# A change to a kernel

A Trainium2 kernel in raw Bass. Each change is traced through the code before it is run; then its result is given, and at the end why.

## The inputs

The reference program's inputs, by name, type and shape:

~~~text
L0_attn_x: float32 [8, 512, 128]
L0_attn_gamma: float32 [128]
L0_attn_beta: float32 [128]
L0_attn_w_ih: float32 [768, 128]
L0_attn_w_hh: float32 [768, 256]
L0_attn_b_ih: float32 [768]
L0_attn_b_hh: float32 [768]
L0_attn_w_out: float32 [128, 256]
L0_attn_b_out: float32 [128]
L0_ffn_gate_W: float32 [8, 128]
L0_ffn_gate_b: float32 [8]
L0_ffn_wi_W: float32 [512, 128]
L0_ffn_wi_b: float32 [512]
L0_ffn_wo_W: float32 [128, 512]
L0_ffn_wo_b: float32 [128]
L0_ffn_lora_A: float32 [8, 4, 128]
L0_ffn_lora_B: float32 [8, 512, 4]
L1_attn_W_in: float32 [1040, 128]
L1_attn_b_in: float32 [1040]
L1_attn_in_ln_w: float32 [128]
L1_attn_in_ln_b: float32 [128]
L1_attn_W_out: float32 [128, 256]
L1_attn_out_ln_w: float32 [128]
L1_attn_out_ln_b: float32 [128]
L1_attn_smear_factor: float32 [16]
L1_attn_log_scale: float32 [16]
L1_ffn_w_gate: int32 [384, 128]
L1_ffn_w_up: int32 [384, 128]
L1_ffn_w_down: int32 [128, 384]
~~~

## The kernel

This version passes the check below. Parts that the changes do not touch are left out, as marked.

~~~python
from contextlib import ExitStack
import concourse.bass as bass
from concourse import mybir
F32 = mybir.dt.float32
BF16 = mybir.dt.bfloat16
FP16 = mybir.dt.float16
I32 = mybir.dt.int32
U32 = mybir.dt.uint32
ALU = mybir.AluOpType
ACT = mybir.ActivationFunctionType
AX = mybir.AxisListType
P = 128
B, S, D = 8, 512, 128
NT = S // P
H = 256
HC = H // P
F, E, R = 512, 8, 4
FC = F // P
HEADS, DH = 16, 16
DE = HEADS * DH
# ... lines 21 to 23 left out
NEG_BIG = -1e10
U = 4
NSTEP = HC * B
GS = P // B
NG = S // GS
class Signal:
    def __init__(self, sem, per=1, credit=0):
        self.sem, self.per, self.credit = sem, per, credit
    def value(self, eng, b, k=None):
        v = b * self.per + (self.credit + (self.per if k is None else k))
        return v if isinstance(v, int) else eng.snap(v)
    def before(self, eng, b):
        return self.value(eng, b, 0)
def build(nc, x_d, gamma_d, beta_d, w_ih_d, w_hh_d, b_ih_d, b_hh_d, w_out_d, b_out_d,
# ... lines 38 to 40 left out
    top = ExitStack()
    with top:
        def sb(ctx, name, shape, dt=F32):
            return ctx.enter_context(nc.sbuf_tensor(name, shape, dt))
        X = sb(top, "X", [P, NT * B, D])
        by_sequence = X[:, :, :].rearrange("p (t b) d -> p t b d", b=B)
        MV = sb(top, "MV", [P, B * NT, 2])
        RR = sb(top, "RR", [P, B * NT])
        half = sb(top, "half", [P, B * NT])
        eps = sb(top, "eps", [P, NT])
        ident = sb(top, "ident", [P, P])
        identb = sb(top, "identb", [P, P], BF16)
        identh = sb(top, "identh", [P, P], FP16)
        winT = sb(top, "winT", [P, 4 * DE + HEADS])
# ... lines 55 to 64 left out
        bqk = sb(top, "bqk", [P, 4])
        ilw = sb(top, "ilw", [P, 1])
        ilb = sb(top, "ilb", [P, 1])
# ... lines 68 to 70 left out
        bvpy = sb(top, "bvpy", [P, 2 * DE + HEADS])
        olw = sb(top, "olw", [P, D])
        olb = sb(top, "olb", [P, D])
        iota_e = sb(top, "iota_e", [P, E, R])
        hs8 = sb(top, "hs8", [8, 6])
        qsc = sb(top, "qsc", [P, 6])
# ... lines 77 to 86 stand in the diff
        def x_moments(dve, s_t, m, st, mv, kept):
            with dve.Fori(0, NT) as k:
                for b in range(B):
                    dve.bn_stats(s_t[:, b, :], X[:, bass.ds(dve.snap(k * B + b), 1), :].rearrange("p o d -> p (o d)")).then_inc(st.sem, 1)
# ... lines 91 to 95 left out
        def by_sequences(first, last):
            return lambda x: x.rearrange("p (t b) -> p t b", b=B)[:, :, first:last]
        def token_scales(pool, tmp, step, view, done=0):
            var, tmp, rr, power = view(MV[:, :, 1]), view(tmp[:, :]), view(RR[:, :]), view(half[:, :])
            pool.tensor_scalar(tmp, var, 1.0 + EPS, EPS * EPS, ALU.mult, ALU.add).then_inc(step, 1)
            pool.wait_ge(step, done + 1)
            pool.tensor_tensor(rr, tmp, power, ALU.pow).then_inc(step, 1)
# ... lines 103 to 115 left out
        XM = sb(gru_scope, "XM", [P, NG + 2, D])
# ... lines 117 to 142 left out
        loads_x = signal("loads_x", 16)
        loads_f = signal("loads_second_layer")
        loads_late = signal("loads_late")
# ... lines 146 to 149 left out
        ctx = ExitStack()
        with ctx:
# ... lines 152 to 215 left out
            def _(pool):
# ... lines 217 to 226 left out
                pool.affine_select(out=ident[:, :], in_=ident[:, :], compare_op=ALU.not_equal, fill=1.0, base=0,
                                   pattern=[[-1, P]], channel_multiplier=1).then_inc(consts.sem, 1)
                pool.affine_select(out=sel8[:, :], in_=sel8[:, :], compare_op=ALU.is_ge, fill=0.0, base=0,
                                   pattern=[[1, P]], channel_multiplier=-DH).then_inc(consts.sem, 1)
                pool.wait_ge(consts.sem, 10)
                pool.tensor_copy(identb[:, :], ident[:, :]).then_inc(consts.sem, 1)
                pool.affine_select(out=sel8[:, :], in_=sel8[:, :], compare_op=ALU.is_ge, fill=0.0, base=DH - 1,
                                   pattern=[[-1, P]], channel_multiplier=DH).then_inc(consts.sem, 1)
                pool.memset(brow[:, :], 0.0).then_inc(consts.sem, 1)
# ... lines 236 to 241 stand in the diff
                pe.wait_ge(loads_hh.sem, 16)
                for bank, chunks in enumerate(([(c, 0) for c in range(4)], [(c, 1) for c in range(4)],
                                               [(4, 0), (5, 0), (4, 1), (5, 1)])):
                    for i, (c, kc) in enumerate(chunks):
# ... lines 246 to 300 left out
            def _(dve):
# ... lines 302 to 355 left out
                dve.tensor_tensor(BP[:, :, 2], BR[:, :], BP[:, :, 1], ALU.subtract).then_inc(bias_v.sem, 1)
                dve.wait_ge(high_w.sem, 1)
                dve.scalar_tensor_tensor(flat(W2), flat(whhT), S_gru, flat(W1), ALU.mult, ALU.subtract).then_inc(low_w.sem, 1)
                dve.wait_ge(high_w.sem, 2)
# ... lines 360 to 366 stand in the diff
        ctx = ExitStack()
        with ctx:
# ... lines 369 to 373 left out
            HR = sb(ctx, "HR", [P, 2, NSTEP])
# ... lines 375 to 384 left out
            pZ = PS[:, 2:4, :]
            pN = PS[:, 4:6, :]
# ... lines 387 to 394 stand in the diff
            y_hi = Signal(y_high.sem, 1, 1)
# ... lines 396 to 402 stand in the diff
            hexp = Signal(kept_a.sem, 1, 2)
            hv = Signal(reduced.sem, 1, 4)
            hv_ps = Signal(high_w.sem, 1, 2)
            wsc = Signal(sc_v.sem, 1, 8)
# ... lines 407 to 495 left out
                def value(v):
                    return v if isinstance(v, int) else eng.snap(v)
# ... lines 498 to 544 left out
            def _(sp):
# ... lines 546 to 564 left out
                sp.dma_start(hs8[:, 0:2], smear_d.rearrange("(c h) -> h c", c=2),
                             allow_slow_non_contiguous=True).then_inc(loads_late.sem, 16)
                sp.dma_start(hs8[:, 2:4], log_scale_d.rearrange("(c h) -> h c", c=2),
                             allow_slow_non_contiguous=True).then_inc(loads_late.sem, 16)
                sp.wait_ge(loads_x.sem, loads_x.before(sp, GS))
# ... lines 570 to 584 stand in the diff
                    _, m, r_t, r_s = sets[i]
                    pool.wait_ge(mv[i].sem, mv[i].value(pool, u))
                    pool.tensor_tensor(r_t[:, :], m[:, 1:2], eps[:, 0:1], ALU.add).then_inc(rs[i].sem, 1)
# ... lines 588 to 622 left out
                def product(gate, p, k, state, mc, kc, W, part):
                    bank, g = gates[gate]
                    w = (HC * g + mc) * P
                    at = (mc * U + k) * B
                    return pe.matmul(bank[:, p, at:at + B], W[:, kc, w:w + P], state[:, part, kc, :],
                                     start=False, stop=True, skip_group_check=True)
# ... lines 629 to 1127 left out
        KM, KF = 99, 102
        NG4 = HEADS // 4
        STACK_DMAS = 13
        SINGLES, PAIRS, ALL4 = ((0,), (1,), (2,), (3,)), ((0, 1), (2, 3)), ((0, 1, 2, 3),)
        ITEMS = (SINGLES, SINGLES, PAIRS, ALL4)
        FIRST = (0, 4, 8, 10, 11)
        NI = FIRST[-1]
        SLOTS = NI * NG4
        ctx = ExitStack()
        with ctx:
# ... lines 1138 to 1140 left out
            QS = sb(ctx, "QS", [P, 2, HEADS, S], BF16)
            KS = sb(ctx, "KS", [P, 2, HEADS, S], BF16)
            VV = sb(ctx, "VV", [P, 2, NT, HEADS, 32])
            SP = sb(ctx, "SP", [P, 2, NT, DE])
            PT = sb(ctx, "PT", [P, 2, 4, S])
            XN = sb(ctx, "XN", [P, NT, D])
            XT = sb(ctx, "XT", [P, 2, S])
            QF = sb(ctx, "QF", [P, 2, S])
            KF_ = sb(ctx, "KF_", [P, 2, S])
            KK = sb(ctx, "KK", [P, 2, S])
            PQ = sb(ctx, "PQ", [P, 2, 3, S], BF16)
            PK = sb(ctx, "PK", [P, 2, 3, S], BF16)
            RES = sb(ctx, "RES", [P, S])
            YB = sb(ctx, "YB", [P, NT, HEADS])
            SG = sb(ctx, "SG", [P, NT, HEADS])
            PR = sb(ctx, "PR", [P, NT, HEADS])
# ... lines 1157 to 1163 stand in the diff
            QA = sb(ctx, "QA", [P, NT, 4, 32], BF16)
            OT = sb(ctx, "OT", [P, S])
# ... lines 1166 to 1171 left out
            rta = sb(ctx, "rta", [P, B * NT])
            sets = []
# ... lines 1174 to 1183 stand in the diff
            p_x = PS[:, 0:2, :]
            p_e = PS[:, 2:4, :]
            p_o = PS[:, 4, :]
            p_m = PS[:, 5, :]
            p_a = PS[:, 6, :]
            p_b = PS[:, 7, :]
# ... lines 1190 to 1196 stand in the diff
            aaggr = signal("att_x_aggr", NT)
            arst = signal("att_rstd_steps", 2)
            xn = signal("xn_ready", NT)
            xnT_ps = signal("xnT_ps")
            xnT = signal("xnT_ready")
            y_ps = signal("y_ps")
            yb = signal("yb_ready")
            th = signal("gate_tanh_ready")
            sg = signal("gate_sigmoid_ready")
            qk_ps = signal("qk_ps", 4)
# ... lines 1207 to 1213 stand in the diff
            sp_ = signal("silu_ready", NT)
            pos_ps = signal("pos_ps")
            ka = signal("ka_ready", 5)
            kaT_ps = signal("kaT_ps")
            kaT = signal("kaT_ready")
            q_out = signal("q_parts_to_dram", 16 * 2)
            k_out = signal("k_parts_to_dram", 16 * 2)
# ... lines 1221 to 1277 left out
            dt = signal("downT_kept")
            out_ps = signal("down_ps")
# ... lines 1280 to 1303 stand in the diff
                            (None if before is None else (before, 1 - p, g + NG4)) if g < 0 else
                            (None if after is None else (after, 1 - p, g - NG4)))
# ... lines 1306 to 1333 left out
            def _(sp):
                def project(b, p):
                    at = slice(b, b + 1) if isinstance(b, int) else bass.ds(b, 1)
                    one = lambda ap: ap.rearrange("o a n -> (o a) n") if len(ap.shape) == 3 else ap.rearrange("o s a n -> (o s) a n")
# ... lines 1338 to 1344 stand in the diff
                    sp.dma_start(one(ad[at]), KAT[:, :]).then_inc(a_out.sem, 16)
                    if not (isinstance(b, int) and b < 2):
                        sp.wait_ge(e_ps.sem, sp.snap(b * (NI * NG4) - NI * NG4))
                    sp.wait_ge(q_out.sem, q_out.value(sp, b))
# ... lines 1349 to 1355 stand in the diff
                    sp.dma_start(KS[96:KF, p, :, :], one(ad[at]).rearrange("(h r) n -> r h n", r=6)).then_inc(stack_in[p].sem, 16)
# ... lines 1357 to 1366 stand in the diff
                        project(sp.snap(q * 2 + p), p)
                for b in range(B):
                    sp.wait_ge(x4.sem, b + 1)
                    sp.dma_start(out_d[b].rearrange("(t p) d -> p t d", p=P), by_sequence[:, :, b, :]).then_inc(stored.sem, 16)
                sp.wait_ge(stored.sem, 16 * B)
# ... lines 1372 to 1398 stand in the diff
                    pool.wait_ge(arst.sem, arst.value(pool, b))
# ... lines 1400 to 1422 stand in the diff
                    if i == 24 and b + 1 < B:
                        scales(b + 1)
                def nothing(*_):
                    pass
                def scale(b, i):
# ... lines 1428 to 1462 left out
                def f_add(b):
                    x = by_sequence[:, :, b, :]
                    pool.wait_ge(f_n1.sem, NT * (b + 1))
                    pool.tensor_tensor(x, x, FN[:, b % 2, :, :], ALU.add).then_inc(x4.sem, 1)
# ... lines 1467 to 1473 stand in the diff
                        output(*last, 10)
                    if i == 2:
                        output(*last, 32)
# ... lines 1477 to 1489 left out
            def _(pe):
                def project_qk(b, p, i):
                    first = isinstance(b, int) and b == 0
                    if i == 3:
                        if not first:
                            pe.wait_ge(sp_.sem, 3 if isinstance(b, int) and b == 1 else sp_.value(pe, b, -5))
                        pe.wait_ge(xn.sem, xn.value(pe, b))
                        for t in range(NT):
                            last = pe.transpose(p_b[:, t * P:(t + 1) * P], XN[:, t, :], ident[:, :])
                        last.then_inc(xnT_ps.sem, 1)
                    if i == 6:
                        if not first:
                            pe.wait_ge(sp_.sem, 4 if isinstance(b, int) and b == 1 else sp_.value(pe, b, -4))
                        pe.wait_ge(xnT.sem, xnT.value(pe, b))
                        p_y = p_a[:, 0:NT * HEADS].rearrange("p (t h) -> p t h", t=NT)
                        for t in range(NT):
                            last = pe.matmul(p_y[:, t, :], XT[:, p, t * P:(t + 1) * P], winT[:, 4 * DE:], start=True, stop=True)
                        last.then_inc(y_ps.sem, 1)
                    for c in {6: (0,), 8: (1,), 9: (2,), 10: (3,)}.get(i, ()):
                        if c == 1:
                            pe.wait_ge(yb.sem, yb.value(pe, b))
                        if c >= 2:
                            pe.wait_ge(qk.sem, qk.value(pe, b, c - 1))
                        pe.matmul(PS[:, 7 - c % 2, :], winT[:, c * P:(c + 1) * P], XT[:, p, :],
# ... lines 1514 to 1521 stand in the diff
                        for k in range(t + 1):
                            last = pe.matmul(p_p[:, t, :], (tri if k == t else ones)[:, :], SG[:, k, :],
                                             start=(k == 0), stop=(k == t))
                        if t == NT - 1:
                            last.then_inc(pos_ps.sem, 1)
                    if i == 21:
                        pe.wait_ge(qk.sem, qk.value(pe, b))
                        pe.wait_ge(ka.sem, ka.value(pe, b))
                        p_k = p_a.bitcast(BF16)[0:HEADS * 6, 0:S]
# ... lines 1531 to 1536 stand in the diff
                            if b == 0:
                                pe.wait_ge(bv.sem, 8)
                            if before is None:
# ... lines 1540 to 1581 left out
                def rows_of_maxima(b, p, g, k, in_use):
                    if k == 7:
# ... lines 1584 to 1586 left out
                        for t in range(NT):
# ... lines 1588 to 1596 stand in the diff
                    max_item(b, p, g, it, n)
# ... lines 1598 to 1680 left out
                def turn_out(b):
# ... lines 1682 to 1686 left out
                    for t in range(NT):
                        last = pe.transpose(p_out(b)[:, t * P:(t + 1) * P], DT[:, t * P:(t + 1) * P], ident[:, :])
                    last.then_inc(out_ps.sem, 1)
                def beside_last(i):
# ... lines 1691 to 1697 stand in the diff
                    if i < B:
# ... lines 1699 to 1720 left out
            def _(act):
                act.activation(warm[:, :], half[:, 0:1], ACT.Tanh).then_inc(warmed.sem, 1)
                act.wait_ge(acon2.sem, 1)
                def project_qk(b, p, i):
                    first = isinstance(b, int) and b == 0
                    if i == 4:
                        act.wait_ge(xnT_ps.sem, xnT_ps.value(act, b))
# ... lines 1728 to 1734 stand in the diff
                                           bias=bqs[:, c:c + 1]).then_inc(qk.sem, 1)
                        else:
                            act.activation(KF_[:, c - 2, :], PS[:, 9 - c, :], ACT.Identity, bias=bqk[:, c:c + 1]).then_inc(qk.sem, 1)
                    if i == 8:
                        act.wait_ge(yb.sem, yb.value(act, b))
                        act.activation(SG[:, :, :], YB[:, :, :], ACT.Tanh, scale=0.5).then_inc(th.sem, 1)
                    if i == 22:
                        act.wait_ge(kaT_ps.sem, kaT_ps.value(act, b))
# ... lines 1743 to 1748 stand in the diff
                        act.activation(TH[:, t % 2, :], PS[:, 7 - t % 2, DE:], ACT.Tanh, scale=0.5).then_inc(pth.sem, 1)
                def rows_of_maxima(b, p, g, k, in_use):
# ... lines 1751 to 1754 left out
                def nothing(*_):
# ... lines 1756 to 1808 left out
                def beside_last(i):
                    for b in {18: (0,), 20: (1,)}.get(i, ()):
# ... lines 1811 to 1817 stand in the diff
                        gate(i, 0)
                    if i == 0:
                        values_late(*last, NG4 - 1, 1)
# ... lines 1821 to 1836 left out
                        gate(i, 2)
# ... lines 1838 to 1867 stand in the diff
                            dve.wait_ge(arst.sem, arst.value(dve, b))
                            if not (isinstance(b, int) and b == 0):
                                dve.wait_ge(xnT_ps.sem, xnT_ps.before(dve, b))
                        for t in pair:
                            if isinstance(b, int):
                                at = slice(t * B + b, t * B + b + 1)
# ... lines 1874 to 1885 left out
                    for c in {11: (0,), 13: (1,)}.get(i, ()):
                        dve.wait_ge(qk.sem, qk.value(dve, b, 3 + c))
                        dve.tensor_scalar(KK[:, c, :], KF_[:, c, :], qsc[:, c:c + 1], None, ALU.mult).then_inc(kk1.sem, 1)
                    for c in {12: (0,), 14: (1,)}.get(i, ()):
                        dve.wait_ge(kk1.sem, kk1.value(dve, b, c + 1))
# ... lines 1891 to 1902 stand in the diff
                        moments_out(b + 1)
                    if i == 17:
                        dve.wait_ge(pos_ps.sem, pos_ps.value(dve, b))
                        dve.tensor_copy(KA[:, :, :, 0], p_p).then_inc(ka.sem, 1)
                    if i == 18:
                        dve.wait_ge(ka.sem, ka.value(dve, b, 1))
                        dve.tensor_tensor(PR[:, :, :], p_p, KA[:, :, :, 0], ALU.subtract).then_inc(ka.sem, 1)
                    if i == 19:
                        dve.wait_ge(ka.sem, ka.value(dve, b, 2))
# ... lines 1912 to 1917 stand in the diff
                            dve.wait_ge(gated.sem, gated.value(dve, before))
                        dve.wait_ge(vp_ps.sem, vp_ps.value(dve, b, t + 1))
                        dve.tensor_copy(VV[:, p, t, :, 0:DH], PS[:, 7 - t % 2, 0:DE].rearrange("p (h d) -> p h d", d=DH)).then_inc(vv.sem, 1)
# ... lines 1921 to 1930 left out
                def maxima(b, p, g, it, n):
                    reduce_item(b, g, it, n)
# ... lines 1933 to 2032 left out
                def beside_last(i):
                    for b in {12: (0,), 14: (1,), 33: (2,)}.get(i, ()):
# ... lines 2035 to 2041 stand in the diff
                        hidden(i, 0)
# ... lines 2043 to 2087 left out
~~~

## The check

Each version is built for the chip and then run in the instruction-level simulator with its race detector on. The run must end, and the outputs must be finite and agree with the reference within bounds. A version can fail by a data race, a semaphore race, a deadlock, NaN or inf, wrong values, a read of memory that it has not written, or a refusal by the build. The simulator fills memory that was never written with NaN and refuses most reads of bytes that still belong to an earlier tile.

## Change 1, to the kernel above

~~~diff
--- before.py
+++ after.py
@@ -77,10 +77,16 @@
         kscale = sb(top, "kscale", [P, 4])
         S_gru = kscale[:, 2:3]
         PS = top.enter_context(nc.psum_tensor("PS", [P, 8, 512], F32))
+        tri = sb(top, "tri", [P, P])
+        ones = sb(top, "ones_a", [P, P])
+        maskU = sb(top, "maskU", [P, P], BF16)
+        maskL = sb(top, "maskL", [P, P], BF16)
+        onesw = sb(top, "ones_w", [P, P], BF16)
         def signal(name, per=1, credit=0):
             return Signal(top.enter_context(nc.semaphore(name)), per, credit)
         passed = signal("passed").sem
         warmed = signal("tanh_table_loaded")
+        acon = signal("att_consts")
         def hold(eng, sem, value):
             eng.wait_ge(sem, value)
             eng.sem_inc(passed, 1)
@@ -236,6 +242,18 @@
                 pool.tensor_copy(identh[:, :], ident[:, :]).then_inc(consts.sem, 1)
                 pool.wait_ge(aggr.sem, 2)
                 row_scales(pool, MG[:, 0:2, 0:2], rt[:, :, :], MG[:, 0:2, 2:4], rstd, lambda k: k)
+                pool.memset(tri[:, :], 1.0).then_inc(acon.sem, 1)
+                pool.memset(ones[:, :], 1.0).then_inc(acon.sem, 1)
+                pool.memset(maskU[:, :], 0.0).then_inc(acon.sem, 1)
+                pool.memset(maskL[:, :], 0.0).then_inc(acon.sem, 1)
+                pool.memset(onesw[:, :], 1.0).then_inc(acon.sem, 1)
+                pool.wait_ge(acon.sem, 5)
+                pool.affine_select(out=tri[:, :], in_=tri[:, :], compare_op=ALU.is_ge, fill=0.0, base=0,
+                                   pattern=[[1, P]], channel_multiplier=-1).then_inc(acon.sem, 1)
+                pool.affine_select(out=maskU[:, :], in_=maskU[:, :], compare_op=ALU.is_ge, fill=NEG_BIG, base=0,
+                                   pattern=[[-1, P]], channel_multiplier=1).then_inc(acon.sem, 1)
+                pool.affine_select(out=maskL[:, :], in_=maskL[:, :], compare_op=ALU.is_ge, fill=NEG_BIG, base=0,
+                                   pattern=[[1, P]], channel_multiplier=-1).then_inc(acon.sem, 1)
             @block.tensor
             def _(pe):
                 pe.wait_ge(consts.sem, 12)
@@ -360,7 +378,6 @@
                 dve.scalar_tensor_tensor(V2[:, :], wihT[:, :], S_gru, V1[:, :], ALU.mult, ALU.subtract).then_inc(low_w.sem, 1)
                 dve.wait_ge(y_high.sem, 1)
                 dve.tensor_tensor(Y2[:, 0:P], PS[:, 0, 0:P], Y1[:, 0:P], ALU.subtract).then_inc(y_low.sem, 1)
-        xs_d = nc.dram_tensor("x_steps", (S, B, D), F32).ap()
         SLOTS = GS
         RG = 3
         LAG = 2
@@ -387,8 +404,7 @@
             hr_start = signal("hr_start")
             x_stats = Signal(stats.sem, 1, 2)
             x_aggr = Signal(aggr.sem, 1, 2)
-            x_back0 = Signal(loads_x.sem, 16, 32 * GS)
-            x_back = Signal(loads_late.sem, 16, 16 * N_LATE)
+            x_back = Signal(loads_x.sem, 16, 32 * GS)
             x_rstd = Signal(rstd.sem, 3, 3)
             yn = Signal(y_ready.sem, 1, 2)
             y_ps = Signal(yT_ps.sem, 1, 1)
@@ -396,7 +412,6 @@
             y_lo = Signal(y_low.sem, 1, 1)
             x_kept = signal("x_moments_kept")
             x_done = signal("x_rows_ready")
-            x_out = signal("x_rows_to_dram", 16)
             batch_ps = Signal(turned.sem, 1, 5)
             batch_in = Signal(kept.sem, 1, 2)
             casts = Signal(bias_v.sem, 1, 11)
@@ -570,15 +585,12 @@
                 for t in range(GS):
                     load_x(sp, t, X_NEXT, NG, loads_x)
                 sp.wait_ge(loads_late.sem, 16 * N_LATE)
+                sp.wait_ge(loads_x.sem, loads_x.before(sp, 2 * GS))
                 for u in range(NG):
                     sp.wait_ge(x_done.sem, u + 1)
-                    sp.dma_start(xs_d[u * GS:(u + 1) * GS].rearrange("t b d -> (t b) d"), XM[:, u, :]).then_inc(x_out.sem, 16)
-                    k = u // (NG // NT)
-                    if u % (NG // NT) == NG // NT - 1:
-                        sp.wait_ge(x_out.sem, 16 * (u + 1))
-                        for first, n, back in ((0, 1, x_back0), (1, B - 1, x_back)):
-                            sp.dma_start(X[:, k * B + first:k * B + first + n, :],
-                                         xs_d[k * P:(k + 1) * P, first:first + n, :]).then_inc(back.sem, 16)
+                    k, first = u // (NG // NT), (u % (NG // NT)) * GS
+                    sp.dma_start(X[first:first + GS, k * B:(k + 1) * B, :].rearrange("p n d -> p (n d)"),
+                                 XM[:, u, :]).then_inc(x_back.sem, 16)
             @block.gpsimd
             def _(pool):
                 def scale(u, i):
@@ -1157,7 +1169,6 @@
             KA = sb(ctx, "KA", [P, NT, HEADS, 6], BF16)
             KAT = sb(ctx, "KAT", [HEADS * 6, S], BF16)
             bv3 = sb(ctx, "bv3", [P, 2 * DE], BF16)
-            onesw = sb(ctx, "ones_w", [P, P], BF16)
             TH = sb(ctx, "TH", [P, 2, DE])
             MX = sb(ctx, "MX", [P, 2, 4, NT])
             MR = sb(ctx, "MR", [P, 4, NT])
@@ -1174,10 +1185,6 @@
             for i in range(2):
                 sets.append((sb(ctx, f"sta{i}", [P, NT, 6]), sb(ctx, f"mva{i}", [P, NT, 2]),
                              sb(ctx, f"rt_a{i}", [P, NT]), sb(ctx, f"rs_a{i}", [P, NT])))
-            tri = sb(ctx, "tri", [P, P])
-            ones = sb(ctx, "ones_a", [P, P])
-            maskU = sb(ctx, "maskU", [P, P], BF16)
-            maskL = sb(ctx, "maskL", [P, P], BF16)
             bqs = sb(ctx, "bqs", [P, 2])
             warm = sb(ctx, "warm4", [P, 1])
             onesb = sb(ctx, "onesb", [KM - 96, S], BF16)
@@ -1190,7 +1197,6 @@
             bvr = PT[:, 0, 0:2, :]
             bvp = PT[:, 1, 0:2, :].rearrange("p a n -> p (a n)").bitcast(BF16)[:, 0:6 * DE].rearrange("p (k n) -> p k n", k=3)
             bv = signal("v_bias_parts")
-            acon = signal("att_consts")
             ones_set = signal("ones_row_set")
             acon2 = signal("q_bias_ready")
             astats = signal("att_x_stats", NT)
@@ -1207,7 +1213,9 @@
             qk = signal("qk_ready", 4)
             kk1 = signal("k_scaled", 2)
             kk2 = signal("k_smeared", 2)
-            parts = signal("parts_ready", 16)
+            parts_q = signal("q_parts_ready", 8)
+            parts_k = signal("k_parts_ready", 8)
+            first_in = [signal("first_stacks_in", 16 * 14), Signal(x_done.sem, 16 * 12, NG)]
             vp_ps = signal("vp_ps", NT)
             vv = signal("values_ready", NT)
             pth = signal("silu_tanh_ready", NT)
@@ -1280,24 +1288,25 @@
             f_n1 = signal("e_n1_ready", NT)
             x4 = signal("x4_ready")
             stored = signal("stored", 16)
+            def turn(b, c):
+                return (0, 2, 1, 3)[c] if isinstance(b, int) and b == 0 else c
             block = ctx.enter_context(nc.Block())
-            def sequences(eng, item, max_parts, values_late, heads_out, rows_of_maxima, output, project_v, project_qk, maxima, beside_last):
+            def sequences(eng, item, max_parts, values_late, heads_out, rows_of_maxima, output, project_v, project_qk, maxima, first_sequence, beside_last):
                 def start():
-                    for i in range(SLOTS):
-                        project_qk(0, 0, i)
+                    first_sequence()
                     for i in range(SLOTS):
                         project_v(0, 0, i, None)
-                    for i in range(SLOTS):
-                        project_qk(1, 1, i)
                     for j in range(NT):
                         for n in range(len(ITEMS[j])):
                             maxima(0, 0, 0, j, n)
                     for k in range(NI):
                         max_parts(0, 0, 0, k)
                         rows_of_maxima(0, 0, 0, k, None)
-                    for j in range(NT):
-                        for n in range(len(ITEMS[j])):
-                            maxima(0, 0, 1, j, n)
+                    items = [(j, n) for j in range(NT) for n in range(len(ITEMS[j]))]
+                    for i in range(SLOTS):
+                        project_qk(1, 1, i)
+                        if i % 4 == 3:
+                            maxima(0, 0, 1, *items[i // 4])
                 def body(b, p, before, after, after2):
                     def group(g):
                         return (b, p, g) if 0 <= g < NG4 else (
@@ -1338,7 +1347,7 @@
                     def head_rows(dram, s):
                         return one(dram[at])[s, :, :].rearrange("(h d) n -> d h n", d=DH)
                     for c in range(2):
-                        sp.wait_ge(parts.sem, parts.value(sp, b, 4 * (c + 1)))
+                        sp.wait_ge(parts_q.sem, parts_q.value(sp, b, 4 * (c + 1)))
                         sp.dma_start(one(qd[at])[:, c * P:(c + 1) * P, :].rearrange("s p n -> p s n"),
                                      PQ[:, c, :, :]).then_inc(q_out.sem, 16)
                     sp.wait_ge(kaT.sem, kaT.value(sp, b))
@@ -1349,7 +1358,7 @@
                     for r, part in enumerate((0, 0, 0, 1, 1, 2)):
                         sp.dma_start(QS[r * DH:(r + 1) * DH, p, :, :], head_rows(qd, part)).then_inc(stack_in[p].sem, 16)
                     for c in range(2):
-                        sp.wait_ge(parts.sem, parts.value(sp, b, 8 + 4 * (c + 1)))
+                        sp.wait_ge(parts_k.sem, parts_k.value(sp, b, 4 * (c + 1)))
                         sp.dma_start(one(kd[at])[:, c * P:(c + 1) * P, :].rearrange("s p n -> p s n"),
                                      PK[:, c, :, :]).then_inc(k_out.sem, 16)
                     sp.wait_ge(a_out.sem, a_out.value(sp, b))
@@ -1357,10 +1366,38 @@
                     sp.wait_ge(k_out.sem, k_out.value(sp, b))
                     for r, part in enumerate((0, 1, 2, 0, 1, 0)):
                         sp.dma_start(KS[r * DH:(r + 1) * DH, p, :, :], head_rows(kd, part)).then_inc(stack_in[p].sem, 16)
+                def project_first():
+                    def out(c, parts, done, dram, src):
+                        sp.wait_ge(parts.sem, parts.value(sp, 0, 4 * (c + 1)))
+                        sp.dma_start(dram[0][:, c * P:(c + 1) * P, :].rearrange("s p n -> p s n"), src[:, c, :, :]).then_inc(done.sem, 16)
+                    def back(dst, dram, order, heads, done):
+                        for r, part in enumerate(order):
+                            sp.dma_start(dst[r * DH:(r + 1) * DH, 0, heads, :],
+                                         dram[0][part].rearrange("(h d) n -> d h n", d=DH)[:, heads, :]).then_inc(done.sem, 16)
+                    q_order, k_order = (0, 0, 0, 1, 1, 2), (0, 1, 2, 0, 1, 0)
+                    h0, h1, h23 = slice(0, 4), slice(4, 8), slice(8, HEADS)
+                    out(0, parts_q, q_out, qd, PQ)
+                    out(0, parts_k, k_out, kd, PK)
+                    sp.wait_ge(q_out.sem, 16)
+                    back(QS, qd, q_order, h0, first_in[0])
+                    sp.wait_ge(k_out.sem, 16)
+                    back(KS, kd, k_order, h0, first_in[0])
+                    out(1, parts_q, q_out, qd, PQ)
+                    sp.wait_ge(kaT.sem, kaT.value(sp, 0))
+                    sp.dma_start(ad[0], KAT[:, :]).then_inc(a_out.sem, 16)
+                    back(QS, qd, q_order, h1, first_in[1])
+                    sp.wait_ge(a_out.sem, a_out.value(sp, 0))
+                    sp.dma_start(KS[96:KF, 0, :, :], ad[0].rearrange("(h r) n -> r h n", r=6)).then_inc(first_in[0].sem, 16)
+                    back(KS, kd, k_order, h1, first_in[1])
+                    out(1, parts_k, k_out, kd, PK)
+                    sp.wait_ge(q_out.sem, 32)
+                    back(QS, qd, q_order, h23, stack_in[0])
+                    sp.wait_ge(k_out.sem, 32)
+                    back(KS, kd, k_order, h23, stack_in[0])
                 sp.wait_ge(ones_set.sem, 1)
-                for p in range(2):
-                    sp.dma_start(QS[96:KM, p, :, :], onesb[:, :].unsqueeze(1).to_broadcast([KM - 96, HEADS, S])).then_inc(stack_in[p].sem, 16)
-                project(0, 0)
+                for p, done in ((0, first_in[0]), (1, stack_in[1])):
+                    sp.dma_start(QS[96:KM, p, :, :], onesb[:, :].unsqueeze(1).to_broadcast([KM - 96, HEADS, S])).then_inc(done.sem, 16)
+                project_first()
                 project(1, 1)
                 with sp.Fori(1, B // 2) as q:
                     for p in range(2):
@@ -1372,27 +1409,6 @@
             @block.gpsimd
             def _(pool):
                 pool.memset(onesb[:, :], 1.0).then_inc(ones_set.sem, 1)
-                pool.memset(tri[:, :], 1.0).then_inc(acon.sem, 1)
-                pool.memset(ones[:, :], 1.0).then_inc(acon.sem, 1)
-                pool.memset(maskU[:, :], 0.0).then_inc(acon.sem, 1)
-                pool.memset(maskL[:, :], 0.0).then_inc(acon.sem, 1)
-                pool.memset(onesw[:, :], 1.0).then_inc(acon.sem, 1)
-                pool.wait_ge(acon.sem, 5)
-                pool.wait_ge(aaggr.sem, aaggr.value(pool, 0))
-                token_scales(pool, rta, arst.sem, by_sequences(0, 1), 0)
-                pool.wait_ge(arst.sem, arst.value(pool, 0))
-                pool.memset(VV[:, :, :, :, DH:32], 0.0).then_inc(acon.sem, 1)
-                pool.memset(KA[:, :, :, :], 1.0).then_inc(acon.sem, 1)
-                pool.memset(QA[:, :, :, :], 1.0).then_inc(acon.sem, 1)
-                pool.wait_ge(acon.sem, 8)
-                pool.memset(VV[:, :, :, :, DH:DH + 1], 1.0).then_inc(acon.sem, 1)
-                pool.affine_select(out=tri[:, :], in_=tri[:, :], compare_op=ALU.is_ge, fill=0.0, base=0,
-                                   pattern=[[1, P]], channel_multiplier=-1).then_inc(acon.sem, 1)
-                pool.affine_select(out=maskU[:, :], in_=maskU[:, :], compare_op=ALU.is_ge, fill=NEG_BIG, base=0,
-                                   pattern=[[-1, P]], channel_multiplier=1).then_inc(acon.sem, 1)
-                pool.affine_select(out=maskL[:, :], in_=maskL[:, :], compare_op=ALU.is_ge, fill=NEG_BIG, base=0,
-                                   pattern=[[1, P]], channel_multiplier=-1).then_inc(acon.sem, 1)
-                pool.wait_ge(acon.sem, 12)
                 def scales(b):
                     pool.wait_ge(aaggr.sem, aaggr.value(pool, b))
                     token_scales(pool, rta, arst.sem, by_sequences(b, b + 1), 2 * b)
@@ -1400,23 +1416,31 @@
                 def split(b, i):
                     c = i % 2
                     if i < 2:
-                        src, dst = QF, PQ
-                        hold(pool, qk.sem, qk.value(pool, b, i + 1))
+                        src, dst, parts = QF, PQ, parts_q
+                        hold(pool, qk.sem, qk.value(pool, b, 1 + turn(b, i)))
                         if not (isinstance(b, int) and b == 0):
                             hold(pool, q_out.sem, q_out.before(pool, b))
                     else:
-                        src, dst = KK, PK
+                        src, dst, parts = KK, PK, parts_k
                         hold(pool, kk2.sem, kk2.value(pool, b, c + 1))
                         if not (isinstance(b, int) and b == 0):
                             hold(pool, k_out.sem, k_out.before(pool, b))
                     pool.tensor_copy(dst[:, c, 0, :], src[:, c, :]).then_inc(parts.sem, 1)
-                    pool.wait_ge(parts.sem, parts.value(pool, b, 4 * i + 1))
+                    pool.wait_ge(parts.sem, parts.value(pool, b, 4 * c + 1))
                     pool.tensor_tensor(RES[:, :], src[:, c, :], dst[:, c, 0, :], ALU.subtract).then_inc(parts.sem, 1)
-                    hold(pool, parts.sem, parts.value(pool, b, 4 * i + 2))
+                    hold(pool, parts.sem, parts.value(pool, b, 4 * c + 2))
                     pool.tensor_copy(dst[:, c, 1, :], RES[:, :]).then_inc(parts.sem, 1)
-                    pool.wait_ge(parts.sem, parts.value(pool, b, 4 * i + 3))
+                    pool.wait_ge(parts.sem, parts.value(pool, b, 4 * c + 3))
                     pool.tensor_tensor(dst[:, c, 2, :], RES[:, :], dst[:, c, 1, :], ALU.subtract).then_inc(parts.sem, 1)
-                    hold(pool, parts.sem, parts.value(pool, b, 4 * i + 4))
+                    hold(pool, parts.sem, parts.value(pool, b, 4 * c + 4))
+                def first_sequence():
+                    scales(0)
+                    split(0, 0)
+                    pool.memset(VV[:, :, :, :, DH:32], 0.0).then_inc(acon.sem, 1)
+                    pool.wait_ge(acon.sem, 9)
+                    pool.memset(VV[:, :, :, :, DH:DH + 1], 1.0).then_inc(acon.sem, 1)
+                    split(0, 1)
+                    scales(1)
                 def project_qk(b, p, i):
                     for c in {8: (0,), 10: (1,), 14: (2,), 16: (3,)}.get(i, ()):
                         split(b, c)
@@ -1467,7 +1491,7 @@
                 def beside_last(i):
                     for b in {13: (0,), 15: (1,), 35: (2,)}.get(i, ()):
                         f_scale(b, 0)
-                sequences(pool, nothing, nothing, nothing, nothing, nothing, output, nothing, project_qk, nothing, beside_last)
+                sequences(pool, nothing, nothing, nothing, nothing, nothing, output, nothing, project_qk, nothing, first_sequence, beside_last)
                 last = (B - 1, 1)
                 for i in range(B + 2):
                     if i == 0:
@@ -1514,8 +1538,6 @@
                                   start=True, stop=True).then_inc(qk_ps.sem, 1)
                     for t in {12: (0, 1), 13: (2,), 14: (3,)}.get(i, ()):
                         if t == 0:
-                            if first:
-                                pe.wait_ge(acon.sem, 12)
                             pe.wait_ge(qk.sem, qk.value(pe, b, 3))
                             pe.wait_ge(sg.sem, sg.value(pe, b))
                         p_p = p_b[:, 0:NT * HEADS].rearrange("p (t h) -> p t h", t=NT)
@@ -1531,6 +1553,33 @@
                         for t in range(NT):
                             last = pe.transpose(p_k[:, t * P:(t + 1) * P], KA[:, t, :, :].rearrange("p h r -> p (h r)"), identb[:, :])
                         last.then_inc(kaT_ps.sem, 1)
+                def first_sequence():
+                    pe.wait_ge(xn.sem, xn.value(pe, 0))
+                    for t in range(NT):
+                        last = pe.transpose(p_b[:, t * P:(t + 1) * P], XN[:, t, :], ident[:, :])
+                    last.then_inc(xnT_ps.sem, 1)
+                    pe.wait_ge(xnT.sem, xnT.value(pe, 0))
+                    def product(c, bank):
+                        pe.matmul(PS[:, bank, :], winT[:, c * P:(c + 1) * P], XT[:, 0, :], start=True, stop=True).then_inc(qk_ps.sem, 1)
+                    product(0, 7)
+                    product(2, 0)
+                    for t in range(NT):
+                        last = pe.matmul(p_a[:, t * HEADS:(t + 1) * HEADS], XT[:, 0, t * P:(t + 1) * P], winT[:, 4 * DE:], start=True, stop=True)
+                    last.then_inc(y_ps.sem, 1)
+                    product(1, 1)
+                    product(3, 2)
+                    pe.wait_ge(acon.sem, 8)
+                    pe.wait_ge(sg.sem, sg.value(pe, 0))
+                    for t in range(NT):
+                        for k in range(t + 1):
+                            last = pe.matmul(PS[:, 3, t * HEADS:(t + 1) * HEADS], (tri if k == t else ones)[:, :], SG[:, k, :],
+                                             start=(k == 0), stop=(k == t))
+                    last.then_inc(pos_ps.sem, 1)
+                    pe.wait_ge(ka.sem, ka.value(pe, 0))
+                    p_k = p_a.bitcast(BF16)[0:HEADS * 6, 0:S]
+                    for t in range(NT):
+                        last = pe.transpose(p_k[:, t * P:(t + 1) * P], KA[:, t, :, :].rearrange("p h r -> p (h r)"), identb[:, :])
+                    last.then_inc(kaT_ps.sem, 1)
                 def project_v(b, p, i, before):
                     for t in {29: (0,), 31: (1,), 33: (2,), 35: (3,)}.get(i, ()):
                         if t == 0:
@@ -1588,9 +1637,11 @@
                             last = pe.transpose(p_m.bitcast(BF16)[:, t * P:(t + 1) * P], QA[:, t, :, :].rearrange("p i r -> p (i r)"), identb[:, :])
                         last.then_inc(m_ps.sem, 1)
                 def stacks(b, p, g):
-                    if g == 0:
-                        loaded = b * (STACK_DMAS * 8) + (STACK_DMAS * 16 - STACK_DMAS * 8 * p + 16)
-                        pe.wait_ge(stack_in[p].sem, loaded if isinstance(b, int) else pe.snap(loaded))
+                    if b == 0 and g < 2:
+                        pe.wait_ge(first_in[g].sem, first_in[g].value(pe, 0))
+                    if g == (2 if b == 0 else 0):
+                        loaded = STACK_DMAS * 16 * (b // 2 + 1)
+                        pe.wait_ge(stack_in[p].sem, loaded + 16 if p else loaded - 16)
                 def maxima(b, p, g, it, n):
                     if it == 0 and n == 0:
                         stacks(b, p, g)
@@ -1691,7 +1742,7 @@
                     if i == 28:
                         pe.wait_ge(mx_.sem, mx_.value(pe, B - 1))
                         turn_in(0)
-                sequences(pe, item, nothing, values_late, heads_out, rows_of_maxima, output, project_v, project_qk, maxima, beside_last)
+                sequences(pe, item, nothing, values_late, heads_out, rows_of_maxima, output, project_v, project_qk, maxima, first_sequence, beside_last)
                 last = (B - 1, 1)
                 pe.wait_ge(ex.sem, ex.value(pe, B - 1, NI * NG4 - 1))
                 for i in range(B + 1):
@@ -1728,7 +1779,8 @@
                         act.activation(XT[:, p, :], p_b, ACT.Identity, scale=ilw[:, 0:1], bias=ilb[:, 0:1]).then_inc(xnT.sem, 1)
                     for c in {7: (0,), 9: (1,), 10: (2,), 11: (3,)}.get(i, ()):
                         if c == 0 and not first:
-                            act.wait_ge(parts.sem, parts.before(act, b))
+                            act.wait_ge(parts_q.sem, parts_q.before(act, b))
+                            act.wait_ge(parts_k.sem, parts_k.before(act, b))
                         act.wait_ge(qk_ps.sem, qk_ps.value(act, b, c + 1))
                         if c < 2:
                             act.activation(QF[:, c, :], PS[:, 7 - c, :], ACT.Identity, scale=qsc[:, 4 + c:5 + c],
@@ -1743,6 +1795,23 @@
                         if not first:
                             act.wait_ge(a_out.sem, a_out.before(act, b))
                         act.activation(KAT[:, :], p_a.bitcast(BF16)[0:HEADS * 6, 0:S], ACT.Copy).then_inc(kaT.sem, 1)
+                def first_sequence():
+                    act.wait_ge(xnT_ps.sem, xnT_ps.value(act, 0))
+                    act.activation(XT[:, 0, :], p_b, ACT.Identity, scale=ilw[:, 0:1], bias=ilb[:, 0:1]).then_inc(xnT.sem, 1)
+                    def queries(c, bank):
+                        act.wait_ge(qk_ps.sem, qk_ps.value(act, 0, 1 + turn(0, c)))
+                        act.activation(QF[:, c, :], PS[:, bank, :], ACT.Identity, scale=qsc[:, 4 + c:5 + c], bias=bqs[:, c:c + 1]).then_inc(qk.sem, 1)
+                    def keys(c, bank):
+                        act.wait_ge(qk_ps.sem, qk_ps.value(act, 0, 1 + turn(0, 2 + c)))
+                        act.activation(KF_[:, c, :], PS[:, bank, :], ACT.Identity, bias=bqk[:, 2 + c:3 + c]).then_inc(qk.sem, 1)
+                    queries(0, 7)
+                    keys(0, 0)
+                    act.wait_ge(yb.sem, yb.value(act, 0))
+                    act.activation(SG[:, :, :], YB[:, :, :], ACT.Tanh, scale=0.5).then_inc(th.sem, 1)
+                    queries(1, 1)
+                    keys(1, 2)
+                    act.wait_ge(kaT_ps.sem, kaT_ps.value(act, 0))
+                    act.activation(KAT[:, :], p_a.bitcast(BF16)[0:HEADS * 6, 0:S], ACT.Copy).then_inc(kaT.sem, 1)
                 def project_v(b, p, i, before):
                     for t in {30: (0,), 32: (1,), 34: (2,), 36: (3,)}.get(i, ()):
                         act.wait_ge(vv.sem, vv.value(act, b, t + 1))
@@ -1811,7 +1880,7 @@
                         normal_in(b)
                     if i == 29:
                         high(0)
-                sequences(act, item, nothing, values_late, nothing, rows_of_maxima, output, project_v, project_qk, nothing, beside_last)
+                sequences(act, item, nothing, values_late, nothing, rows_of_maxima, output, project_v, project_qk, nothing, first_sequence, beside_last)
                 last = (B - 1, 1)
                 for i in range(B + 2):
                     if i < B:
@@ -1838,30 +1907,38 @@
             @block.vector
             def _(dve):
                 dve.tensor_tensor(bqs[:, :], bqk[:, 0:2], qsc[:, 4:6], ALU.mult).then_inc(acon2.sem, 1)
+                dve.memset(KA[:, :, :, :], 1.0).then_inc(acon2.sem, 1)
+                dve.memset(QA[:, :, :, :], 1.0).then_inc(acon2.sem, 1)
                 def moments(b, t):
                     dve.bn_stats(STa[:, t, :], X[:, t * B + b, :]).then_inc(astats.sem, 1)
                 def moments_out(b):
                     dve.wait_ge(astats.sem, astats.value(dve, b))
                     for t in range(NT):
                         dve.bn_aggr(MV[:, t * B + b, :], STa[:, t, :]).then_inc(aaggr.sem, 1)
-                def value_bias():
-                    dve.tensor_copy(bvp[:, 0, :], bvpy[:, 0:2 * DE]).then_inc(bv.sem, 1)
-                    dve.wait_ge(bv.sem, 1)
-                    dve.tensor_tensor(bvr[:, 0, :], bvpy[:, 0:2 * DE], bvp[:, 0, :], ALU.subtract).then_inc(bv.sem, 1)
-                    dve.wait_ge(bv.sem, 2)
-                    dve.tensor_copy(bvp[:, 1, :], bvr[:, 0, :]).then_inc(bv.sem, 1)
-                    dve.wait_ge(bv.sem, 3)
-                    dve.tensor_tensor(bvp[:, 2, :], bvr[:, 0, :], bvp[:, 1, :], ALU.subtract).then_inc(bv.sem, 1)
-                    dve.wait_ge(bv.sem, 4)
-                    dve.tensor_scalar(bvr[:, 0, :], bvp[:, 0, :], ident[:, 0:1], None, ALU.mult).then_inc(bv.sem, 1)
-                    dve.wait_ge(bv.sem, 5)
-                    dve.scalar_tensor_tensor(bvr[:, 1, :], bvp[:, 1, :], ident[:, 1:2], bvr[:, 0, :], ALU.mult, ALU.add).then_inc(bv.sem, 1)
-                    dve.wait_ge(bv.sem, 6)
-                    dve.scalar_tensor_tensor(bv3[:, :], bvp[:, 2, :], ident[:, 2:3], bvr[:, 1, :], ALU.mult, ALU.add).then_inc(bv.sem, 2)
-                dve.wait_ge(x_back0.sem, x_back0.value(dve, NT - 1))
+                def value_bias(steps):
+                    for n in steps:
+                        if n:
+                            dve.wait_ge(bv.sem, n)
+                        if n == 0:
+                            dve.tensor_copy(bvp[:, 0, :], bvpy[:, 0:2 * DE]).then_inc(bv.sem, 1)
+                        if n == 1:
+                            dve.tensor_tensor(bvr[:, 0, :], bvpy[:, 0:2 * DE], bvp[:, 0, :], ALU.subtract).then_inc(bv.sem, 1)
+                        if n == 2:
+                            dve.tensor_copy(bvp[:, 1, :], bvr[:, 0, :]).then_inc(bv.sem, 1)
+                        if n == 3:
+                            dve.tensor_tensor(bvp[:, 2, :], bvr[:, 0, :], bvp[:, 1, :], ALU.subtract).then_inc(bv.sem, 1)
+                        if n == 4:
+                            dve.tensor_scalar(bvr[:, 0, :], bvp[:, 0, :], ident[:, 0:1], None, ALU.mult).then_inc(bv.sem, 1)
+                        if n == 5:
+                            dve.scalar_tensor_tensor(bvr[:, 1, :], bvp[:, 1, :], ident[:, 1:2], bvr[:, 0, :], ALU.mult, ALU.add).then_inc(bv.sem, 1)
+                        if n == 6:
+                            dve.scalar_tensor_tensor(bv3[:, :], bvp[:, 2, :], ident[:, 2:3], bvr[:, 1, :], ALU.mult, ALU.add).then_inc(bv.sem, 2)
+                value_bias((0, 1, 2, 3))
+                dve.wait_ge(x_back.sem, x_back.value(dve, NG - 1))
                 for t in range(NT):
                     moments(0, t)
                 moments_out(0)
+                value_bias((4, 5, 6))
                 def project_qk(b, p, i):
                     for pair in {0: (0, 1), 1: (2, 3)}.get(i, ()) and ({0: (0, 1), 1: (2, 3)}[i],):
                         if i == 0:
@@ -1891,12 +1968,8 @@
                         dve.scalar_tensor_tensor(KK[:, c, 1:S], KF_[:, c, 0:S - 1], qsc[:, 2 + c:3 + c], KK[:, c, 1:S],
                                                  ALU.mult, ALU.add).then_inc(kk2.sem, 1)
                     p_p = p_b[:, 0:NT * HEADS].rearrange("p (t h) -> p t h", t=NT)
-                    if b == 0 and i == 15:
-                        value_bias()
                     if 20 <= i < 20 + NT and b + 1 < B:
                         if i == 20:
-                            if b == 0:
-                                dve.wait_ge(x_back.sem, x_back.value(dve, NT - 1))
                             dve.wait_ge(aaggr.sem, aaggr.value(dve, b))
                         moments(b + 1, i - 20)
                     if i == 24 and b + 1 < B:
@@ -1912,6 +1985,50 @@
                         dve.tensor_copy(KA[:, :, :, 1], PR[:, :, :]).then_inc(ka.sem, 1)
                         dve.wait_ge(ka.sem, ka.value(dve, b, 3))
                         dve.tensor_tensor(KA[:, :, :, 2], PR[:, :, :], KA[:, :, :, 1], ALU.subtract).then_inc(ka.sem, 2)
+                def first_sequence():
+                    dve.wait_ge(arst.sem, arst.value(dve, 0))
+                    for t in range(NT):
+                        at = t * B
+                        dve.tensor_scalar(XN[:, t, :], X[:, at, :], MV[:, at, 0:1], RR[:, at:at + 1],
+                                          ALU.subtract, ALU.mult).then_inc(xn.sem, 1)
+                    def smear(c):
+                        dve.wait_ge(qk.sem, qk.value(dve, 0, 1 + turn(0, 2 + c)))
+                        dve.tensor_scalar(KK[:, c, :], KF_[:, c, :], qsc[:, c:c + 1], None, ALU.mult).then_inc(kk1.sem, 1)
+                        dve.wait_ge(kk1.sem, c + 1)
+                        dve.scalar_tensor_tensor(KK[:, c, 1:S], KF_[:, c, 0:S - 1], qsc[:, 2 + c:3 + c], KK[:, c, 1:S],
+                                                 ALU.mult, ALU.add).then_inc(kk2.sem, 1)
+                    def split(c):
+                        rest = PT[:, 0, 3, :]
+                        dve.wait_ge(kk2.sem, c + 1)
+                        dve.tensor_copy(PK[:, c, 0, :], KK[:, c, :]).then_inc(parts_k.sem, 1)
+                        dve.wait_ge(parts_k.sem, 4 * c + 1)
+                        dve.tensor_tensor(rest, KK[:, c, :], PK[:, c, 0, :], ALU.subtract).then_inc(parts_k.sem, 1)
+                        dve.wait_ge(parts_k.sem, 4 * c + 2)
+                        dve.tensor_copy(PK[:, c, 1, :], rest).then_inc(parts_k.sem, 1)
+                        dve.wait_ge(parts_k.sem, 4 * c + 3)
+                        dve.tensor_tensor(PK[:, c, 2, :], rest, PK[:, c, 1, :], ALU.subtract).then_inc(parts_k.sem, 1)
+                    smear(0)
+                    dve.wait_ge(y_ps.sem, y_ps.value(dve, 0))
+                    dve.tensor_tensor(YB[:, :, :], p_a[:, 0:NT * HEADS].rearrange("p (t h) -> p t h", t=NT),
+                                      bvpy[:, 2 * DE:].unsqueeze(1).to_broadcast([P, NT, HEADS]), ALU.add).then_inc(yb.sem, 1)
+                    split(0)
+                    dve.wait_ge(th.sem, th.value(dve, 0))
+                    dve.tensor_scalar(SG[:, :, :], SG[:, :, :], 0.5, 0.5, ALU.mult, ALU.add).then_inc(sg.sem, 1)
+                    smear(1)
+                    p_p = PS[:, 3, 0:NT * HEADS].rearrange("p (t h) -> p t h", t=NT)
+                    dve.wait_ge(acon2.sem, 3)
+                    dve.wait_ge(pos_ps.sem, pos_ps.value(dve, 0))
+                    dve.tensor_copy(KA[:, :, :, 0], p_p).then_inc(ka.sem, 1)
+                    dve.wait_ge(ka.sem, 1)
+                    dve.tensor_tensor(PR[:, :, :], p_p, KA[:, :, :, 0], ALU.subtract).then_inc(ka.sem, 1)
+                    dve.wait_ge(ka.sem, 2)
+                    dve.tensor_copy(KA[:, :, :, 1], PR[:, :, :]).then_inc(ka.sem, 1)
+                    dve.wait_ge(ka.sem, 3)
+                    dve.tensor_tensor(KA[:, :, :, 2], PR[:, :, :], KA[:, :, :, 1], ALU.subtract).then_inc(ka.sem, 2)
+                    split(1)
+                    for t in range(NT):
+                        moments(1, t)
+                    moments_out(1)
                 def project_v(b, p, i, before):
                     for t in {30: (0,), 32: (1,), 34: (2,), 36: (3,)}.get(i, ()):
                         if t == 0 and before is not None:
@@ -2035,7 +2152,7 @@
                         moments_in(b)
                     if i == 31:
                         f_low(0)
-                sequences(dve, item, max_parts, nothing, heads_out, nothing, output, project_v, project_qk, maxima, beside_last)
+                sequences(dve, item, max_parts, nothing, heads_out, nothing, output, project_v, project_qk, maxima, first_sequence, beside_last)
                 last = (B - 1, 1)
                 for i in range(B + 1):
                     if i < B:
~~~

### Trace

1. The hunks, in order.
 - Top: `tri`, `ones`, `maskU`, `maskL`, `onesw` and the signal `acon` move to the top scope, and pool fills them in the setup block.
 - GRU block: `xs_d`, `x_out` and `x_back0` go. `x_back` now counts on `loads_x.sem` with credit 512. SP copies `XM[:, u, :]` straight into `X`.
 - Attention signals: `parts` splits into `parts_q` and `parts_k`. `first_in` is new, and its second member sits on `x_done.sem`. `turn` is new.
 - `start()`: `first_sequence` replaces `project_qk(0, 0, i)`. `project_qk(1, 1, i)` is interleaved with group 1 maxima.
 - SP: `project_first` is new. PE, ACT, DVE and pool each get a `first_sequence`. It uses PSUM banks 0 to 3, 6 and 7.
 - PE `stacks` gets new counts. DVE fills `KA` and `QA`, and `value_bias` is taken in steps.

2. Constants on `acon`. Five memsets give 5, and the pool waits 5. Three selects give 8, and PE waits 8. In `first_sequence` the first `VV` memset gives 9, the pool waits 9, and the column of ones gives 10. No printed wait for 12 remains. The count closes.

3. Index of the copy into `X`. GS = 16 and NG = 32. For u = 0, k = 0 and first = 0. For u = 13, k = 1 and first = 80. For u = 31, k = 3 and first = 112. The source partition is t*8+b. The destination is partition first+t, slot k*8+b. Flattened, both sides run t, b, d, with 16,384 elements each. The removed route put step k*128+p, sequence b, in the same place. The destination reaches partitions through dim 0 only, as the Trainium skill's DMA page demands. The values close.

4. Count on `loads_x`. SP waits 16*32 = 512 before the first copy, so load increments cannot mix with the copies' increments. Thirty-two copies add 512. DVE waits `x_back.value(dve, NG - 1)` = 31*16 + 512 + 16 = 1024, the full total. Reads of `X` by `moments(0, t)` are ordered.

5. Who orders the reads of `XM`? The old loop had `sp.wait_ge(x_out.sem, 16 * (u + 1))` at u = 7, 15, 23 and 31. The last wait, 512, proved that every DMA reading `XM` had completed before SP left the block. The new loop issues the copy of u = 31 and then ends. The only printed wait that proves it complete is the DVE's 1024 wait in the attention block. `XM` belongs to `gru_scope`, while `X` belongs to `top`. Leaving the return DMA in flight was harmless when it touched only DRAM and `X`. It is now a read of scoped memory.

6. What runs in attention before or beside that DVE wait? SP itself does `sp.wait_ge(ones_set.sem, 1)` and then writes `QS[96:KM, p, :, :]` for p = 0 and 1. `ones_set` comes from a pool memset that waits for nothing. DVE writes `KA`, `QA` and `bvp` ahead of its wait. None of these waits for `loads_x` at 1024. The Trainium skill's DMA page says that two DMAs on one queue are not ordered and that only the full completion count proves the end of a transfer. SP having issued the copy is therefore no order.

7. Do bytes coincide? `XM` takes 34*128*4 = 17,408 B per partition. `QS` takes 32,768 B and `KS` as much. QS, KS, VV, SP, PT, XN, XT, QF, KF_, KK, PQ and PK alone come to 32+32+16+8+16+2+4+4+4+4+6+6 = 134 KiB, and `X` adds 16. The scope's name and this demand point to `gru_scope` being closed and its bytes taken again from just above `top`. There `QS` and `KS` cover 64 KiB. The closing line and the addresses are left out. An unchanged hidden wait could not cover the last copy, since the old `loads_x` ended at 512 + 4*16 = 576. Overlap is likely, not proved.

8. First products. PE issues c = 0, 2, 1, 3 into banks 7, 0, 1, 2. ACT waits 1, 2, 3, 4 through `turn`. `smear(0)` waits qk 2, `smear(1)` waits 4, and pool `split(0, 1)` waits 3. All match.

9. PSUM reuse. Product 0 overwrites bank 7 after `xnT`. Bank 6 transposes wait `ka` 5, after the DVE read of `p_a`. Group 0 maxima wait `first_in[0]`, which needs the `ad` DMA, hence `kaT`, hence ACT's earlier reads of banks 0, 1 and 2. ACT is strict FIFO. Bank 3 is read by DVE before `ka` reaches 5. Closed.

10. Stack counts. `first_in[0]`: ones 1, Q 6, K 6, `ad` 1 = 14, waited as 224. `first_in[1]`: 12 DMAs = 192 on top of 32, waited as 224. The skill's DMA page asks for a dedicated semaphore that is 0 at first DMA use, and `x_done` stands at 32 there. The arithmetic still holds, and what the check makes of it is not stated. `stack_in[0]` gets 12*16 = 192, waited at b = 0, g = 2 as 208-16. At b = 2 it is 400 = 192+208. At b = 1, p = 1 it is 224 = 14*16. At b = 7 it is 208*4+16 = 848 = 16+4*208.

11. DRAM round trip. `q_out` 16 is waited before `out(1, ...)` adds more, so 16 means chunk 0, the rows of heads 0 to 7. `h0` and `h1` lie in it. Heads 8 to 15 wait 32. The keys do likewise.

12. DVE order. `KA` is filled before `acon2` reaches 3, and DVE waits 3 before writing its parts. `rest` is `PT[:, 0, 3, :]`, apart from `bvr` and `bvp`. In `split(1)` it is rewritten after `parts_k` 5. `bv` goes 1, 2, 3, 4, 5, 6, 8, and PE waits 8. `moments(1, t)` reuses `STa` after `arst`, which the pool raises only after `aaggr` 4. Closed.

13. Deadlock. Pool `split(0, 1)` needs only ACT's third product. `scales(1)` needs DVE's `moments_out(1)`, which waits for nothing from `scales(1)`. SLOTS is 44, and `items[i // 4]` runs 0 to 10, which is 11 items. SP's chain needs only first-sequence work. No cycle shows.

14. Weighing. Counts, indices and banks close. The remaining defect is step 5: the removed `x_out` wait was also the release of `XM`, and nothing replaces it before the attention block's first writes. It bites if those bytes are reused, which the sizes make likely. The forecast is a data race between the last XM-to-X DMAs and an early attention write such as the ones rows of `QS`, with the unseen layout as the doubt.

Verdict before the run: it fails with a data race (chance of passing: 42 in 100).

### Result

The version failed with a data race.

~~~text
RaceCondition: Single-core race (core 0)
WRITE(QS) without proper synchronization with prior op READ(XM) that updates loads_x to 528, but this WRITE only waited on loads_x >= 512. Both are SDMA packets (numbered per (queue, engine) ring, over the whole run, in the order their producers registered them): prior is packets on HWDGE queue of SP (qSPDynamicHW) engines 0,1,2,3,4,5,6,7,8,9,10,11,12,13,14,15 (#69 on engine 0); current is packets on HWDGE queue of SP (qSPDynamicHW) engines 0,1,2 (#101 on engine 0): the two DMAs spray these bytes over their engines differently (or the simulator does not know which engine moves which byte of on [cut]
Prior Instruction I-318 :  SP DMACopy wait:S[x_rows_ready]>=1 out=[dt.float32@X_set:[[4096, 16], [128, 8], [1, 128]]] in=[dt.float32@XM_set:[[4352, 128], [1, 1], [1, 128]]] queue=qSPDynamicHW mode=Copy oob_is_err=True cce_op=AluOpType.bypass single_packet=False ant_dge_precooked=False  update:S[loads_x]+=16
Current Instruction I-38110 :  SP DMACopy wait:S[ones_row_set]>=1 out=[dt.bfloat16@QS_set+1572864:[[16384, 3], [512, 16], [1, 512]]] in=[dt.bfloat16@onesb_set:[[512, 3], [0, 16], [1, 512]]] queue=qSPDynamicHW mode=Copy oob_is_err=True cce_op=AluOpType.bypass single_packet=False ant_dge_precooked=False  update:S[first_stacks_in]+=16
~~~

## Trying a fix

Step 5 found it. The prior `READ(XM)` is the copy of u = 0, raising `loads_x` from 512 to 528; the `WRITE(QS)` is the ones-row DMA behind `ones_set`, still covered only by 512. One SP wait for 1024 after the loop releases all of `XM`, likely for every engine at the block's end.

~~~diff
--- before.py
+++ after.py
@@ -592,4 +592,5 @@
                     sp.dma_start(X[first:first + GS, k * B:(k + 1) * B, :].rearrange("p n d -> p (n d)"),
                                  XM[:, u, :]).then_inc(x_back.sem, 16)
+                sp.wait_ge(x_back.sem, x_back.value(sp, NG - 1))
             @block.gpsimd
             def _(pool):
~~~

The wait takes 512 + 32*16 = 1024, which all 32 copies supply, so it can end and SP issues no write into `QS` before every read of `XM` has landed. The removed `x_out` wait stood at the same place, so no new cycle appears. It adds no memory or semaphore. The doubts are faults hidden so far: DMA increments on `x_done`, the dropped PE wait for `acon` 12, and left-out lines of the attention block. Chance of passing: 77 in 100.

The patched version passed the check.

The pass confirms the wait for 1024 as a cure under the check; the patched version was not run on a chip. The patch gives up the overlap of outstanding copies with the start of the attention block. "stood at the same place" is inexact: `x_out` was awaited inside the loop, at u = 7, 15, 23 and 31, and the last of these waits came before the last two return DMAs. That the block's end carries the order to other engines remains a guess at left-out lines.

## Why change 1 failed

The deciding rule concerns a write after a read. Within one ring, that is one queue of one DMA engine, a later packet's write comes after an earlier packet's read, but nothing is ordered across engines. The message puts the copy's packets on engines 0 to 15 and those of the `QS` write on engines 0 to 2, so the shared queue of SP does not order the two DMAs. The full completion count does, once SP waits for it. Before the change, `sp.wait_ge(x_out.sem, 16 * (u + 1))` reached 512 at u = 31 and proved every DMA's read of `XM` complete. A chip has the same hole. A late copy is more likely than u = 0 to be still in flight there, but which of the late copies share bytes with the ones rows is not printed, and no chip run shows it.

The trace in hindsight. The forecast was right, by the true cause. Step 5 decided it, with step 6 naming the `QS` ones rows as an early writer. Step 14 is too narrow in "the last XM-to-X DMAs": SP waited for no copy of the 32, and the reported one is u = 0, the first. Step 7 rested on left-out addresses; its sum of 134 KiB recounts correctly, and the message settles the overlap of `QS` with `XM`. Step 10's doubt over `first_in[1]` on `x_done.sem` is settled for the simulator only: the patched version leaves that line alone and passes.

To carry over. When a change removes a wait on a DMA, check whether that wait also released the buffer that the DMA reads. A later write to those bytes must be ordered after the read: for example by a wait for the full completion count, unless it is a DMA write whose packets follow the reads of the same bytes on the same ring.
